# A change to a kernel

A Trainium2 kernel in raw Bass. Each change is traced through the code before it is run; then its result is given, and at the end why.

## The inputs

From the reference program:

~~~python
kernel_name = 'mk_flamingo_gated_d2_seqx_r4_d0dbe0'
~~~

The reference program's inputs, by name, type and shape:

~~~text
x: float32 [4, 512, 512]
ctx_512: float32 [4, 512, 128]
g_xattn: float32 [2]
g_ffn: float32 [2]
L0_ffn_w_gate: float32 [512, 8]
L0_ffn_w_gate_up: float32 [8, 512, 512]
L0_ffn_w_down: float32 [8, 256, 512]
L0_ffn_w_sh_gate_up: float32 [512, 2048]
L0_ffn_w_sh_down: float32 [1024, 512]
L1_ffn_gate_w: float32 [512, 32]
L1_ffn_wg: float32 [32, 512, 192]
L1_ffn_wu: float32 [32, 512, 192]
L1_ffn_wd: float32 [32, 192, 512]
L1_ffn_sg: float32 [512, 384]
L1_ffn_su: float32 [512, 384]
L1_ffn_sd: float32 [384, 512]
~~~

## The kernel

This version passes the check below. Parts that the changes do not touch are left out, as marked.

~~~python
from contextlib import ExitStack
import concourse.bass as bass
from concourse import mybir
ALU = mybir.AluOpType
ACT = mybir.ActivationFunctionType
AX = mybir.AxisListType
F32 = mybir.dt.float32
F32R = mybir.dt.float32r
I32 = mybir.dt.int32
P = 128
B, S, H = 4, 512, 512
TOK = B * S
TT = TOK // P
TPB = S // P
QH, KVH = 32, 8
D = H // QH
G = QH // KVH
KVD = KVH * D
EPS = 1e-5
UNITS = B * KVH
# ... lines 21 to 34 left out
RING_ORDER = [entry for k in range(KVH) for entry in ring_order(k)]
RING_BANK = {entry: i % 3 for i, entry in enumerate(RING_ORDER)}
RING_BANK[RING_ORDER[-1]] = 1
def make_attention(nc, layer, t):
    x = t["x"]
    with ExitStack() as ctx:
        def sb(name, shape, dt=F32):
            return ctx.enter_context(nc.sbuf_tensor(f"{name}_{layer}", shape, dt))
        def sem(name):
            return t["sem"]("attn_" + name)
        score_ps = ctx.enter_context(nc.psum_tensor(f"score_ps_{layer}", [P, 2, 2, S], F32))
        ring_ps = ctx.enter_context(nc.psum_tensor(f"ring_ps_{layer}", [P, 3, S], F32))
        out_ps = ctx.enter_context(nc.psum_tensor(f"out_ps_{layer}", [P, S], F32))
        xh = sb("xh", [P, TPB, 2, KVH, PAIR])
        ctx_tok = sb("ctx_tok", [P, TT, KVD])
        ctx_T = sb("ctx_T", [P, 2, TOK])
        k_hi, k_lo = sb("k_hi", [P, 2, TOK], F32R), sb("k_lo", [P, 2, TOK], F32R)
        v_ones = sb("v_ones", [P, RING, TPB, 32])
        stats, mean_var, rstd, minus_half = t["stats"], t["mean_var"], t["rstd"], t["minus_half"]
        gate_raw = sb("gate_raw", [P, 2])
        gate = t["gates"]
        q_raw = sb("q_raw", [P, 2, S])
        q_hi, q_lo = sb("q_hi", [P, 2, 2, S], F32R), sb("q_lo", [P, 2, 2, S], F32R)
        no_max = sb("no_max", [P // 4, 2, S])
        q_turned = sb("q_turned", [P, RING, 2, S], F32R)
        k_turned = sb("k_turned", [P, RING, S], F32R)
        maxima = sb("maxima", [P, 2, TPB, G])
        max_parts = sb("max_parts", [P, 2, TPB, 2 * G], F32R)
        max_rows = sb("max_rows", [2 * G, 2, S], F32R)
        probs = sb("probs", [P, 2, 2, 2, S])
# ... lines 65 to 72 stand in the diff
        q_turns, q_copied, q_hi_made, q_split = sem("q_turns"), sem("q_copied"), sem("q_hi_made"), sem("q_split")
        placed = [sem("placed_even"), sem("placed_odd")]
        max_scored, max_taken = sem("max_scored"), sem("max_taken")
        max_hi, max_split, max_turned, max_copied = sem("max_hi"), sem("max_split"), sem("max_turned"), sem("max_copied")
        max_placed = [sem("max_placed_even"), sem("max_placed_odd")]
# ... lines 78 to 87 stand in the diff
                step(B, k)
        def stage(b, k, lag):
            if isinstance(b, int) and not 0 <= b * KVH + k - lag < UNITS:
                return None
            return b * KVH + (k - lag)
        def batch_head(b, k, lag):
            return b + (k - lag) // KVH, (k - lag) % KVH
        def past(b, k, n):
            return not isinstance(b, int) or b * KVH + k >= n
        def turn_of(b, k):
            if k % 2 == 0 or (isinstance(b, int) and b == B):
                return None
            return b * (KVH // 2) + (k + 3) // 2
        def max_place(b, k, i):
            lag, n = LAG_MAX - (i + AHEAD) // SLOTS, (i + AHEAD) % SLOTS
            return lag, n, stage(b, k, lag)
        def ring(k, what, i=0):
            return ring_ps[:, RING_BANK[k, what, i], :]
# ... lines 106 to 126 stand in the diff
                    sp.nop(nofuse=True)
                if past(b, k, 2):
                    sp.wait_ge(placed[k % 2], b * (16 * PLACES * KVH // 2) + 16 * PLACES * (k // 2))
                    sp.nop(nofuse=True)
                half, rows = k // 4, slice((k % 4) * PAIR, (k % 4 + 1) * PAIR)
                for part, src in ((0, k_hi), (1, k_lo), (2, k_hi)):
                    sp.dma_start(k_turned[part:P:4, k, :].bitcast(F32), src[rows, half, bass.ds(b * S, S)].bitcast(F32)
                                 ).then_inc(placed[k % 2], 16)
                sp.dma_start(q_turned[3:P:4, k, :, :].bitcast(F32), no_max[:]).then_inc(placed[k % 2], 16)
                sp.wait_ge(q_split, b * (KVH // 2) + (2 * (k // 4) + 2))
                sp.nop(nofuse=True)
                for part, src in ((0, q_hi), (1, q_hi), (2, q_lo)):
                    sp.dma_start(q_turned[part:P:4, k, :, :].bitcast(F32), src[rows, half, :, :].bitcast(F32)
                                 ).then_inc(placed[k % 2], 16)
            def place_max(b, k):
                if (u := stage(b, k, LAG_NEG)) is None:
# ... lines 143 to 146 left out
                    sp.dma_start(q_turned[3 + 4 * part:P:64, slot, :, :].bitcast(F32),
                                 max_rows[part * G:(part + 1) * G, par, :].bitcast(F32)).then_inc(max_placed[par], 16)
            def step(b, k):
# ... lines 150 to 156 stand in the diff
            pool.memset(no_max[:], 0.0).then_inc(filled, 1)
            pool.memset(k_turned[:].bitcast(F32), -1.0).then_inc(filled, 1)
            pool.memset(v_ones[:], 0.0).then_inc(pool_set, 1)
# ... lines 160 to 162 left out
            def root(b, n=0):
                tiles = slice(b * TPB, (b + 1) * TPB)
                pool.wait_ge(ln_var, n + b + 1)
                pool.tensor_tensor(out=rstd[:, tiles], in0=mean_var[:, tiles, 1], in1=minus_half[:, tiles], op=ALU.pow
                                   ).then_inc(ln_rstd, 1)
            def put_v(b, k):
# ... lines 169 to 171 left out
                if past(b, k, LAG_MAX + RING):
                    pool.wait_ge(pv_done, TPB * u + (TPB - TPB * RING))
                    pool.nop(nofuse=True)
                pool.tensor_copy(v_ones[:, (k - LAG_MAX) % RING, :, 0:D], ctx_tok[:, bass.ds(bb * TPB, TPB), g * D:(g + 1) * D]
                                 ).then_inc(v_ready, 1)
            def split_max(b, k):
# ... lines 178 to 181 left out
                if past(b, k, LAG_NEG + 2):
                    pool.wait_ge(max_turned, u + (-1))
                pool.nop(nofuse=True)
                pool.tensor_copy(max_parts[:, par, :, 0:G], maxima[:, par, :, :]).then_inc(max_hi, 1)
                pool.wait_ge(max_hi, u + 1)
                pool.nop(nofuse=True)
                pool.tensor_tensor(out=max_parts[:, par, :, G:2 * G], in0=maxima[:, par, :, :],
                                   in1=max_parts[:, par, :, 0:G].bitcast(F32), op=ALU.subtract).then_inc(max_split, 1)
            def split_q(b, k):
                if (turn := turn_of(b, k)) is None:
# ... lines 192 to 197 stand in the diff
                        pool.nop(nofuse=True)
                pool.nop(nofuse=True)
                pool.tensor_copy(q_hi[:, half, pair, :], q_raw[:, pair, :]).then_inc(q_hi_made, 1)
                pool.wait_ge(q_hi_made, turn + 1)
                pool.nop(nofuse=True)
                pool.tensor_tensor(out=q_lo[:, half, pair, :], in0=q_raw[:, pair, :], in1=q_hi[:, half, pair, :].bitcast(F32),
                                   op=ALU.subtract).then_inc(q_split, 1)
            def add_x(b, k):
                if (u := stage(b, k, LAG_OUT)) is None:
                    return
                bb, g = batch_head(b, k, LAG_OUT)
                xu = x[:, bass.ds(bb * TPB, TPB), g * (G * D):(g + 1) * (G * D)]
                pool.wait_ge(out_read, u + 1)
                pool.nop(nofuse=True)
                pool.tensor_tensor(out=xu, in0=xu, in1=scaled[:].rearrange("p (c h) d -> p c (h d)", c=TPB), op=ALU.add
# ... lines 213 to 225 stand in the diff
                put_v(b, k)
                split_q(b, k)
# ... lines 228 to 234 stand in the diff
            def ring_bank_free(b, k, what, i=0):
                at = RING_ORDER.index((k, what, i))
                for back in range(1, len(RING_ORDER)):
                    k0, what, i = RING_ORDER[at - back]
                    if RING_BANK[k0, what, i] != RING_BANK[RING_ORDER[at]]:
                        continue
                    b0, k0 = (b, k0) if back <= at else (b, k0 - KVH)
                    if isinstance(b0, int) and b0 * KVH + k0 < -KVH:
                        return
                    if what == "max":
                        _, n, u = max_place(b0, k0, i)
                        if u is not None:
                            return pe.wait_ge(max_taken, SLOTS * u + n + 1)
                    elif what == "neg":
                        if (u := stage(b0, k0, LAG_NEG)) is not None:
                            return pe.wait_ge(max_copied, u + 1)
                    elif what == "out":
                        if (u := stage(b0, k0, LAG_OUT)) is not None:
                            return pe.wait_ge(out_read, u + 1)
                    elif not isinstance(b0, int) or -3 <= b0 * KVH + k0 < UNITS:
                        return pe.wait_ge(q_copied, b0 * (KVH // 2) + (k0 + 3) // 2 + 1)
            def turn_q(b, k):
                if (turn := turn_of(b, k)) is None:
                    return
                pe.wait_ge(ln_done, b * TPB + (TPB if k < 4 else 2 * TPB))
# ... lines 260 to 264 left out
                mm.then_inc(q_turns, 1)
# ... lines 266 to 284 left out
            def score_for_max(b, k, i):
# ... lines 286 to 290 left out
                if n == 0:
                    pe.wait_ge(placed[par], 16 * PLACES * ((u + 2 - par) // 2) if isinstance(u, int) else
                               b * (16 * PLACES * KVH // 2) + 16 * PLACES * ((k - lag) // 2 + 1))
# ... lines 294 to 297 left out
            def score_for_exp(b, k, c, pair, a):
# ... lines 299 to 305 left out
                if a == 1 and (past(b, k, lag + 1) or n >= 2):
# ... lines 307 to 312 left out
            def probs_times_v(b, k, c):
                if (u := stage(b, k, LAG_EXP)) is None:
                    return
                if c == 0:
                    pe.wait_ge(v_ready, u + 1)
                    if past(b, k, LAG_EXP + 1):
# ... lines 319 to 326 left out
            def step(b, k):
                for d in range(SLOTS // 2):
                    c, pair = d // 2, d % 2
                    score_for_max(b, k, 2 * d)
                    score_for_exp(b, k, c + 1, pair, 1)
                    score_for_exp(b, k, c + 1, pair, 0)
                    score_for_max(b, k, 2 * d + 1)
                    if pair == 1:
                        probs_times_v(b, k, c)
                    if d == TURN_NEG_AT:
                        turn_max(b, k)
                    if d == TURN_Q_AT:
# ... lines 339 to 351 stand in the diff
                    return
                act.wait_ge(q_turns, turn + 1)
                if past(b, k, 1):
                    act.wait_ge(q_split, turn + (-1))
                act.activation(q_raw[:, (k + 3) // 2 % 2, :], ring(k, "q"), ACT.Copy).then_inc(q_copied, 1)
            def copy_max(b, k):
                if (u := stage(b, k, LAG_NEG)) is None:
                    return
                par = (k - LAG_NEG) % 2
                act.wait_ge(max_turned, u + 1)
                if past(b, k, LAG_NEG + 2):
                    act.wait_ge(max_placed[par], 16 * u + (0 if par == 0 else -16))
                act.activation(max_rows[:, par, :], ring(k, "neg")[0:2 * G, :], ACT.Copy).then_inc(max_copied, 1)
            def exp(b, k, c, pair):
# ... lines 366 to 368 left out
                if past(b, k, LAG_EXP + 1) or c >= 2:
# ... lines 370 to 372 left out
            def copy_out(b, k):
# ... lines 374 to 376 left out
                if past(b, k, LAG_OUT + 1):
                    act.wait_ge(out_turned, u + 0)
                act.activation(out_rows[:], out_ps[:], ACT.Copy).then_inc(out_copied, 1)
            def step(b, k):
                for n in range(2 * TPB):
                    exp(b, k, n // 2, n % 2)
                    if n == COPY_OUT_AT:
                        copy_out(b, k)
                    if n == COPY_NEG_AT:
# ... lines 386 to 402 stand in the diff
                dve.tensor_scalar(var, var, EPS, None, ALU.add).then_inc(ln_var, 1)
            def normalize(b, c):
                tile = slice(b * TPB + c, b * TPB + c + 1) if isinstance(b, int) else bass.ds(b * TPB + c, 1)
                dve.tensor_scalar(xh[:, c, :, :, :].rearrange("p a u e -> p u a e"),
# ... lines 407 to 431 stand in the diff
                    return
                par, c, h = (k - lag) % 2, n // G, n % G
                if n == 0 and past(b, k, lag + 2):
# ... lines 435 to 438 left out
            def scale_out(b, k):
# ... lines 440 to 445 left out
                if past(b, k, LAG_OUT + 1):
                    dve.wait_ge(x_added, u + 0)
# ... lines 448 to 467 stand in the diff
SOFT_SEMS = ("gathered_a", "gathered_b", "accumulated_a", "accumulated_b")
def make_ffn(nc, layer, t):
# ... lines 470 to 479 left out
    EVERY, DOWN = (4 * HC, 0) if layer == 0 else (3, TPB * FC)
# ... lines 481 to 484 left out
    with ExitStack() as ctx:
        def sb(name, shape, dt=F32):
            return ctx.enter_context(nc.sbuf_tensor(f"{name}_f{layer}", shape, dt))
        def sem(name):
            return t["sem"]("ffn_" + name)
        def soft_sem(name):
            return t["soft_sems"][layer][name]
        def dram(name, shape, dt=F32):
            return nc.dram_tensor(f"{name}_f{layer}", shape, dt, kind="Internal").ap()
        bank = ctx.enter_context(nc.psum_tensor(f"bank_f{layer}", [P, 8, 512], F32))
        xh_rows = dram("xh_rows", (ROWS, H))
        acc_rows = t["out"] if layer == 1 else dram("acc_rows", (ROWS, H))
        sched_dram = dram("sched_dram", (P, 3), I32)
        stats, mean_var, rstd, minus_half = t["stats"], t["mean_var"], t["rstd"], t["minus_half"]
        with ExitStack() as first_use:
            xh = first_use.enter_context(nc.sbuf_tensor(f"xh_f{layer}", [P, 2, TPB, H], F32))
        x_parts = sb("x_parts", [P, 2, HC, S], F32R)
        w_router = sb("w_router", [P, HC, E])
        logits_T = sb("logits_T", [E, S])
        logits = sb("logits", [P, TT, E])
        with ExitStack() as first_use:
            first_use.enter_context(nc.sbuf_tensor(f"w_gu_even_f{layer}", [P, HC, 2 * F], F32))
            slot_hot = first_use.enter_context(nc.sbuf_tensor(f"slot_hot_f{layer}", [P, HOTS, P], F32R))
            tile_hot = first_use.enter_context(nc.sbuf_tensor(f"tile_hot_f{layer}", [P, HOTS, 3, P], F32R))
# ... lines 509 to 527 left out
        ones_e, before, before_n = sb("ones_e", [P, E]), sb("before", [P, E]), sb("before_n", [P, E])
# ... lines 529 to 534 left out
        if layer == 1:
            w_sh_down = sb("w_sh_down", [P, FC, H])
        with ExitStack() as first_use:
            def sb_first(name, shape):
                return first_use.enter_context(nc.sbuf_tensor(f"{name}_f{layer}", shape, F32))
            w_sh_gate, w_sh_up = sb_first("w_sh_gate", [P, HC, FS]), sb_first("w_sh_up", [P, HC, FS])
            if layer == 0:
                w_sh_down = sb_first("w_sh_down", [P, FC, H])
            xT = sb_first("xT", [P, HC, TOK])
            silu_T, h_T = sb_first("silu_T", [P, NBK, S]), sb_first("h_T", [P, FC, S])
            w_sh_parts = first_use.enter_context(nc.sbuf_tensor(f"w_sh_parts_f{layer}", [P, 2, 2, HC, P], F32R))
# ... lines 546 to 549 left out
        ln_stats, ln_var, ln_rstd, ln_done = sem("ln_stats"), sem("ln_var"), sem("ln_rstd"), sem("ln_done")
        weights_in, spare_stored, const_set = (sem(n) for n in ("weights_in", "spare_stored", "const_set"))
        router_in = sem("router_in")
        xh_stored = [sem("xh_stored_even"), sem("xh_stored_odd")]
        xt_turned, xt_copied, lT_done, lT_copied, l_turned, logits_in = (sem(n) for n in
            ("xt_turned", "xt_copied", "lT_done", "lT_copied", "l_turned", "logits_in"))
        shifted, activated, chain = sem("shifted"), sem("activated"), sem("chain")
        mask_ready, ranked, ranks_read, y0_added = sem("mask_ready"), sem("ranked"), sem("ranks_read"), sem("y0_added")
        sched_ready, sched_out, sched_in = sem("sched_ready"), sem("sched_out"), sem("sched_in")
        places_ready, slot_hot_made, tile_hot_made, hot_used = (sem(n) for n in
            ("places_ready", "slot_hot_made", "tile_hot_made", "hot_used"))
        table_ready = sem("table_ready")
        gu_done, silu_done, h_done, y_done, y_read = (sem(n) for n in ("gu_done", "silu_done", "h_done", "y_done", "y_read"))
        acc_set, expert_w = sem("acc_set"), sem("expert_w")
        in_cols, gathered, xg_turned, xg_copied = sem("in_cols"), [soft_sem("gathered_a"), soft_sem("gathered_b")], sem("xg_turned"), sem("xg_copied")
        egu_done, esilu_done, eh_done, eh_turned, eh_copied, ey_done, ey_copied = (sem(n) for n in
            ("egu_done", "esilu_done", "eh_done", "eh_turned", "eh_copied", "ey_done", "ey_copied"))
        gu_hi_done, gu_split, dn_hi_done, dn_split, xg_hi, eh_hi = (sem(n) for n in
            ("gu_hi_done", "gu_split", "dn_hi_done", "dn_split", "xg_hi", "eh_hi"))
        sx_hi, sx_split, sw_hi, sw_split = sem("sx_hi"), sem("sx_split"), sem("sw_hi"), sem("sw_split")
        gate_done = sem("gate_done")
        out_cols = sem("out_cols")
# ... lines 572 to 577 left out
        def _(sp):
# ... lines 579 to 601 left out
            sp.dma_start(acc_rows[0:S, :].rearrange("(n p) d -> p n d", p=P), x[:, 0:TPB, :]).then_inc(acc_set, 16)
# ... lines 603 to 626 left out
        def _(pool):
            pool.wait_ge(ln_var, 1)
            pool.tensor_tensor(out=rstd[:, TT - TPB:TT], in0=mean_var[:, TT - TPB:TT, 1], in1=minus_half[:, TT - TPB:TT],
                               op=ALU.pow).then_inc(ln_rstd, 1)
# ... lines 631 to 697 left out
            def step(i, half, others=None):
                if others is None:
                    others = others_landed(i - 2)
                pool.wait_ge(xg_turned, i + 3)
                gather(i + 4, half)
                scatter(i - 2, half, others)
# ... lines 704 to 723 left out
        def _(pe):
# ... lines 725 to 871 left out
            def step(i, half):
                e_down, e_next = expert_of(i - 2), expert_of(i + 1)
                turn_h(i - 1, 1 - half)
                turn_x(i + 2, half)
                down(i - 2, half, e_down)
                gate_up(i + 1, 1 - half, e_next)
# ... lines 878 to 903 left out
        def _(act):
# ... lines 905 to 934 left out
            def shared_x_hi(g):
                act.wait_ge(gu_done, g * FC)
                act.activation(x_parts[:, 0, :, :], xT[:, :, g * S:(g + 1) * S], ACT.Copy).then_inc(sx_hi, 1)
# ... lines 938 to 1007 left out
            def step(i, half):
                late = split_of(i - 1)
                with act.If(late != 0):
                    gu_hi(late, 1)
                silu(i, half)
                h_hi(i - 1, 1 - half)
                x_hi(i + 2, half)
                e = split_of(i)
                with act.If(e != 0):
                    gu_hi(e, 0)
                y_out(i - 2, half)
                with act.If(late != 0):
                    dn_hi(late)
# ... lines 1021 to 1051 left out
        def _(dve):
            def normalize(i):
                if i >= 2 * TPB:
                    dve.wait_ge(xt_turned, i - 2 * TPB + 1)
                    dve.wait_ge(xh_stored[i // TPB % 2], 16 * (i // (2 * TPB)))
                if i == TT - TPB:
                    dve.wait_ge(ln_rstd, 1)
                dve.tensor_scalar(xh[:, (i // TPB) % 2, i % TPB, :], x[:, i, :], mean_var[:, i, 0:1], rstd[:, i:i + 1],
                                  ALU.subtract, ALU.mult).then_inc(ln_done, 1)
# ... lines 1061 to 1063 left out
            for i in last:
                dve.bn_stats(stats[:, i, :], x[:, i, :]).then_inc(ln_stats, 1)
            dve.wait_ge(ln_stats, TPB)
            for i in last:
                dve.bn_aggr(mean_var[:, i, :], stats[:, i, :]).then_inc(ln_stats, 1)
            dve.wait_ge(ln_stats, 2 * TPB)
# ... lines 1070 to 1084 left out
            if layer == 0:
                dve.wait_ge(logits_in, B)
                then(dve.tensor_reduce(stat1[:], logits[:], AX.X, ALU.max))
                dve.tensor_tensor(above[:], logits[:], over_e(stat1), ALU.subtract).then_inc(shifted, 1)
# ... lines 1089 to 1148 left out
            def experts_ended():
                then(dve.tensor_copy(ends_i[:], ends_f[:]))
                then(dve.tensor_scalar(before[:], ends_f[:], tile_f[:, 0:1], None, ALU.is_le))
                then(dve.tensor_tensor(before_n[:], before[:], tiles_f[:], ALU.mult))
                then(dve.tensor_reduce(ncol[:, 0:1], before[:], AX.X, ALU.add))
                then(dve.tensor_reduce(ncol[:, 1:2], before_n[:], AX.X, ALU.add))
            def next_expert():
                then(dve.tensor_scalar(next_e[:], ncol[:, 0:1], 1.0, None, ALU.add))
                then(dve.tensor_scalar(has_next[:], next_e[:], float(E), None, ALU.is_lt))
                then(dve.tensor_tensor(next_e[:], next_e[:], has_next[:], ALU.mult))
                then(dve.tensor_tensor(has_next[:], ncol[:, 1:2], tile_f[:], ALU.is_equal))
            def schedule_of():
                then(dve.tensor_tensor(sched_f[:, 1:2], next_e[:], has_next[:], ALU.mult))
                then(dve.tensor_scalar(sched_f[:, 0:1], ncol[:, 0:1], float(E - 1), None, ALU.min))
                then(dve.tensor_scalar(turns_i[:, 0:1], ends_i[:, E - 1:E], 1, None, ALU.logical_shift_right))
                then(dve.tensor_scalar(turns_i[:, 1:2], turns_i[:, 0:1], 2.0, -1.0, ALU.mult, ALU.add))
                then(dve.tensor_scalar(turns_i[:, 2:3], turns_i[:, 0:1], 2.0, -2.0, ALU.mult, ALU.add))
            def turn_counts():
                then(dve.tensor_scalar(turns_i[:, 3:4], turns_i[:, 0:1], -1.0, None, ALU.add))
                then(dve.tensor_scalar(turns_i[:, 3:4], turns_i[:, 3:4], 1, None, ALU.logical_shift_right))
                then(dve.tensor_scalar(turns_i[:, 4:5], turns_i[:, 0:1], 1, 1, ALU.bitwise_and, ALU.bitwise_xor))
                then(dve.tensor_scalar(turns_i[:, 5:6], turns_i[:, 0:1], 2.0, -4.0, ALU.mult, ALU.add))
            def last_tokens():
                then(dve.tensor_scalar(first_to[:], cum_t[:, :, TT - 1], float(P), None, ALU.min))
                then(dve.tensor_scalar(last_from[:], tiles_f[:], float(P), float(-P), ALU.mult, ALU.add))
                then(dve.tensor_tensor(total_t[:], cum_t[:], over_t(last_from), ALU.is_le))
                then(dve.tensor_reduce(last_from[:], total_t[:], AX.X, ALU.add))
            def first_tokens():
                then(dve.tensor_tensor(total_t[:], cum_t[:], over_t(first_to), ALU.is_lt))
                then(dve.tensor_scalar(meets[:], first_to[:], float(P), float(TT), ALU.is_lt, ALU.mult))
                then(dve.tensor_reduce(first_to[:], total_t[:], AX.X, ALU.add))
                then(dve.tensor_tensor(first_to[:], first_to[:], meets[:], ALU.add))
            def experts_meet():
                then(dve.tensor_tensor(meets[:, 0:E - 1], first_to[:, 1:E], last_from[:, 0:E - 1], ALU.is_ge))
                then(dve.tensor_copy(meets[:, E - 1:E], ones_e[:, 0:1]))
                then(dve.scalar_tensor_tensor(meets[:], ends_f[:], tile_f[:, 0:1], meets[:], ALU.is_equal, ALU.mult))
                then(dve.tensor_reduce(has_next[:], meets[:], AX.X, ALU.add))
            def landing_counts():
                then(dve.tensor_scalar(sched_i[:, 2:3], tile_f[:], 1.0, None, ALU.add))
                then(dve.tensor_scalar(sched_i[:, 2:3], sched_i[:, 2:3], 1, None, ALU.logical_shift_right))
                then(dve.scalar_tensor_tensor(next_e[:], sched_i[:, 2:3], -1.0, has_next[:], ALU.add, ALU.add))
                then(dve.tensor_scalar(sched_i[:, 2:3], next_e[:], 16.0, 16.0, ALU.mult, ALU.max))
                dve.tensor_copy(sched_i[:, 0:2], sched_f[:]).then_inc(sched_ready, 1)
            def tile_one_hot(n):
# ... lines 1193 to 1195 left out
                dve.scalar_tensor_tensor(tile_hot[:, n % HOTS, :, :], count_f[:, None, :].to_broadcast([P, 3, P]),
                                         tile_of[:, i, k:k + 1],
                                         entry[:, i, k, :, None].bitcast(F32).to_broadcast([P, 3, P]),
# ... lines 1199 to 1204 left out
            def shared_x_lo(g):
                dve.wait_ge(sx_hi, g)
                dve.tensor_tensor(x_parts[:, 1, :, :], xT[:, :, g * S:(g + 1) * S], x_parts[:, 0, :, :].bitcast(F32),
                                  ALU.subtract).then_inc(sx_split, 1)
            def shared_w_lo(n, o):
                f = n % FC
                dve.wait_ge(sw_hi, 2 * (n - FC) + o + 1)
                dve.tensor_tensor(w_sh_parts[:, o, 1, :, :], (w_sh_up if o else w_sh_gate)[:, :, f * P:(f + 1) * P],
                                  w_sh_parts[:, o, 0, :, :].bitcast(F32), ALU.subtract).then_inc(sw_split, 1)
# ... lines 1214 to 1216 left out
            def gu_lo(e, piece):
                dve.wait_ge(gu_hi_done, 2 * e + (piece + 1))
                par = e % 2 if isinstance(e, int) else dve.snap(e % 2)
                rows = slice(piece * HC // 2, (piece + 1) * HC // 2)
                parts = w_gu_parts[:, bass.ds(par, 1), :, rows, :].rearrange("p a s d f -> p (a s) (d f)")
                dve.tensor_tensor(parts[:, 1, :], w_gu[:, bass.ds(par, 1), rows, :].rearrange("p a d f -> p (a d f)"),
                                  parts[:, 0, :].bitcast(F32), ALU.subtract).then_inc(gu_split, 1)
            def finish_table():
                dve.wait_ge(hot_used, PAIRS)
                part = tmp[:].rearrange("p t e -> p (t e)")[:, 0:P]
                then(dve.scalar_tensor_tensor(part, bank[:, TABLE_BANK, 0:P], 0.5, spare_f[:].to_broadcast([P, P]),
# ... lines 1228 to 1242 left out
            for n in range(FC, B * FC):
# ... lines 1244 to 1265 left out
                for c in range(TPB):
# ... lines 1267 to 1270 left out
                    dve.wait_ge(y_done, TPB * g + c + 1)
                    if c == 0:
# ... lines 1273 to 1282 stand in the diff
                return dve.value_load(sched[0:1, bass.ds(i, 1), 1:2].rearrange("a i c -> a (i c)"), min_val=0, max_val=E - 1)
            def dn_lo(e):
                dve.wait_ge(dn_hi_done, e + 1)
                par = e % 2 if isinstance(e, int) else dve.snap(e % 2)
                parts = w_dn_parts[:, bass.ds(par, 1), :, :, :].rearrange("p a s f h -> p (a s) (f h)")
                dve.tensor_tensor(parts[:, 1, :], w_dn[:, bass.ds(par, 1), :, :].rearrange("p a f h -> p (a f h)"),
                                  parts[:, 0, :].bitcast(F32), ALU.subtract).then_inc(dn_split, 1)
            def x_lo(i, half):
                dve.wait_ge(xg_hi, i + 1)
                rows_in(i + 2, half)
                dve.tensor_tensor(xg_T[:, half, 1, :, :].rearrange("p d m -> p (d m)"), bank[:, 6, :],
                                  xg_T[:, half, 0, :, :].rearrange("p d m -> p (d m)").bitcast(F32), ALU.subtract
                                  ).then_inc(xg_copied, 1)
            def h_lo(i, half):
                dve.wait_ge(eh_hi, i + 1)
                dve.tensor_tensor(hg_T[:, half, 1, :, :].rearrange("p f m -> p (f m)"), bank[0:FW, 7, 0:FK * P],
                                  hg_T[:, half, 0, :, :].rearrange("p f m -> p (f m)").bitcast(F32), ALU.subtract
                                  ).then_inc(eh_copied, 1)
            def times_up(i, half):
                dve.wait_ge(esilu_done, i + 1)
                if not isinstance(i, int) or i >= 2:
                    dve.wait_ge(eh_turned, i + (-1))
                dve.tensor_tensor(h_tok[:, half, :], silu_g[:, half, :], bank[:, half, F:2 * F], ALU.mult).then_inc(eh_done, 1)
            def step(i, half):
                late = split_of(i - 1)
                with dve.If(late != 0):
                    gu_lo(late, 1)
                times_up(i, half)
                h_lo(i - 1, 1 - half)
                x_lo(i + 2, half)
                e = split_of(i)
                with dve.If(e != 0):
                    gu_lo(e, 0)
                with dve.If(late != 0):
                    dn_lo(late)
# ... lines 1318 to 1333 left out
            step(2, 0)
            with dve.Fori(1, turns) as turn:
                step(turn * 2 + 1, 1)
                step(turn * 2 + 2, 0)
            h_lo(turns * 2, 0)
    return acc_rows
INPUTS = ["x", "ctx_512", "g_xattn", "g_ffn",
          "L0_ffn_w_gate", "L0_ffn_w_gate_up", "L0_ffn_w_down", "L0_ffn_w_sh_gate_up", "L0_ffn_w_sh_down",
          "L1_ffn_gate_w", "L1_ffn_wg", "L1_ffn_wu", "L1_ffn_wd", "L1_ffn_sg", "L1_ffn_su", "L1_ffn_sd"]
def build_program(nc, arg, out):
    with ExitStack() as ctx:
        x = ctx.enter_context(nc.sbuf_tensor("x_res", [P, TT, H], F32))
        ident = ctx.enter_context(nc.sbuf_tensor("ident", [P, P], F32))
        ident_r = ctx.enter_context(nc.sbuf_tensor("ident_r", [P, P], F32R))
        gates = ctx.enter_context(nc.sbuf_tensor("gates", [P, 2], F32))
        stats = ctx.enter_context(nc.sbuf_tensor("stats", [P, TT, 6], F32))
        mean_var = ctx.enter_context(nc.sbuf_tensor("mean_var", [P, TT, 2], F32))
        rstd = ctx.enter_context(nc.sbuf_tensor("rstd", [P, TT], F32))
        minus_half = ctx.enter_context(nc.sbuf_tensor("minus_half", [P, TT], F32))
        ident_made = ctx.enter_context(nc.semaphore("ident_made"))
        soft_sems = [{name: ctx.enter_context(nc.semaphore(f"{name}_{layer}")) for name in SOFT_SEMS}
                     for layer in range(2)]
        sems = {}
        def sem(name):
            if name not in sems:
                sems[name] = ctx.enter_context(nc.semaphore(name))
            return sems[name]
# ... lines 1361 to 1371 left out
        shared = {"sem": sem, "soft_sems": soft_sems, "x": x, "ident": ident, "ident_r": ident_r, "gates": gates,
                  "stats": stats, "mean_var": mean_var, "rstd": rstd, "minus_half": minus_half,
                  "ctx": arg["ctx_512"], "ctx_T": arg["ctx_T"], "g_xattn": arg["g_xattn"], "g_ffn": arg["g_ffn"],
# ... lines 1375 to 1410 left out
~~~

## The check

Each version is built for the chip and then run in the instruction-level simulator with its race detector on. The run must end, and the outputs must be finite and agree with the reference within bounds. A version can fail by a data race, a semaphore race, a deadlock, NaN or inf, wrong values, a read of memory that it has not written, or a refusal by the build. The simulator fills memory that was never written with NaN and refuses most reads of bytes that still belong to an earlier tile.

## Change 1, to the kernel above

~~~diff
--- before.py
+++ after.py
@@ -65,8 +65,9 @@
         out_rows = sb("out_rows", [P, S])
         recip = sb("recip", [P, SLOTS])
         scaled = sb("scaled", [P, SLOTS, D])
-        ctx_loaded, ctx_T_loaded, gate_loaded = sem("ctx_loaded"), sem("ctx_T_loaded"), sem("gate_loaded")
-        x_loaded = [sem(f"x_loaded_{b}") for b in range(B)]
+        ctx_loaded, gate_loaded = sem("ctx_loaded"), sem("gate_loaded")
+        ctx_T_loaded = [sem(f"ctx_T_loaded_{b}") for b in range(B)]
+        x_first, x_loaded = [sem(f"x_first_{c}") for c in range(TPB)], [sem(f"x_loaded_{b}") for b in range(B)]
         ln_stats, ln_var, ln_rstd, ln_done = sem("ln_stats"), sem("ln_var"), sem("ln_rstd"), sem("ln_done")
         gate_ready, pool_set, filled = sem("gate_ready"), sem("pool_set"), sem("filled")
         k_hi_made, k_lo_made, v_gated, v_ready = sem("k_hi_made"), sem("k_lo_made"), sem("v_gated"), sem("v_ready")
@@ -78,10 +79,8 @@
         scored, exped, pv_done = sem("scored"), sem("exped"), sem("pv_done")
         out_copied, out_turned = sem("out_copied"), sem("out_turned")
         recip_ready, out_read, x_added = sem("recip_ready"), sem("out_read"), sem("x_added")
-        def steps(eng, step):
-            for k in range(KVH):
-                step(0, k)
-            with eng.Fori(1, B) as b:
+        def steps(step):
+            for b in range(B):
                 for k in range(KVH):
                     step(b, k)
             for k in range(LAG_OUT):
@@ -106,21 +105,23 @@
         block = ctx.enter_context(nc.Block())
         @block.sync
         def _(sp):
+            def load_ctx_T(b):
+                sp.dma_start(ctx_T[:, :, b * S:(b + 1) * S], t["ctx_T"][:, :, b * S:(b + 1) * S]).then_inc(ctx_T_loaded[b], 16)
             def load_x(b):
                 sp.dma_start(x[:, b * TPB:(b + 1) * TPB, :],
                              t["x_rows"][b * S:(b + 1) * S, :].rearrange("(n p) d -> p n d", p=P)).then_inc(x_loaded[b], 16)
-            load_x(0)
-            sp.dma_start(ctx_T[:], t["ctx_T"]).then_inc(ctx_T_loaded, 16)
-            for i, g in enumerate((t["g_xattn"], t["g_ffn"])):
-                sp.dma_start(gate_raw[:, i:i + 1], g[layer:layer + 1].rearrange("(a n) -> a n", a=1).to_broadcast([P, 1])
-                             ).then_inc(gate_loaded, 16)
-            sp.dma_start(ctx_tok[:], t["ctx"].rearrange("b (n p) d -> p (b n) d", p=P)).then_inc(ctx_loaded, 16)
-            for b in range(1, B):
-                load_x(b)
+            for c in range(TPB):
+                sp.dma_start(x[:, c, :], t["x_rows"][c * P:(c + 1) * P, :]).then_inc(x_first[c], 16)
+            for b in range(B):
+                load_ctx_T(b)
+                if b == 0:
+                    sp.dma_start(ctx_tok[:], t["ctx"].rearrange("b (n p) d -> p (b n) d", p=P)).then_inc(ctx_loaded, 16)
+                else:
+                    load_x(b)
             def place(b, k):
                 if stage(b, k, 0) is None:
                     return
-                sp.wait_ge(k_lo_made, b + 1)
+                sp.wait_ge(k_lo_made, 2 * b + 2)
                 sp.nop(nofuse=True)
                 if past(b, k, RING):
                     sp.wait_ge(scored, b * (2 * TPB * KVH) + 2 * TPB * (k - RING + 1))
@@ -150,7 +151,7 @@
                 place(b, k)
                 place_max(b, k)
             sp.wait_ge(filled, 2)
-            steps(sp, step)
+            steps(step)
         @block.gpsimd
         def _(pool):
             pool.memset(minus_half[:], -0.5).then_inc(pool_set, 1)
@@ -192,6 +193,8 @@
                     return
                 pair, half = (k + 3) // 2 % 2, (k + 3) // 4 % 2
                 pool.wait_ge(q_copied, turn + 1)
+                if turn == 2:
+                    pool.wait_ge(q_split, 2)
                 if past(b, k, 5):
                     for par in range(2):
                         pool.wait_ge(placed[par], b * (16 * PLACES * KVH // 2) + 32 * PLACES * ((k + 3) // 4 - 1))
@@ -213,13 +216,12 @@
                                    ).then_inc(x_added, 1)
             root(0)
             split_q(-1, 5)
-            split_q(-1, 7)
             pool.wait_ge(ctx_loaded, 16)
             pool.wait_ge(gate_ready, 1)
             pool.tensor_scalar(ctx_tok[:], ctx_tok[:], gate[:, 0:1], None, ALU.mult).then_inc(v_gated, 1)
             def step(b, k):
-                if isinstance(b, int) and b == 0 and 0 < k < B:
-                    root(k)
+                if k == 2 and b < B - 1:
+                    root(b + 1)
                 split_max(b, k)
                 if isinstance(b, int) and b == 0 and k == LAG_MAX:
                     pool.wait_ge(v_gated, 1)
@@ -228,7 +230,7 @@
                 add_x(b, k)
                 if isinstance(b, int) and b == B and k >= 1:
                     root(k - 1, B)
-            steps(pool, step)
+            steps(step)
         @block.tensor
         def _(pe):
             ident, ident_r = t["ident"], t["ident_r"]
@@ -339,13 +341,16 @@
                         turn_q(b, k)
                     if d == TURN_OUT_AT:
                         turn_out(b, k)
-            steps(pe, step)
+            steps(step)
         @block.scalar
         def _(act):
+            for i, g in enumerate((t["g_xattn"], t["g_ffn"])):
+                act.dma_start(gate_raw[:, i:i + 1], g[layer:layer + 1].rearrange("(a n) -> a n", a=1).to_broadcast([P, 1])
+                              ).then_inc(gate_loaded, 16)
             act.wait_ge(gate_loaded, 32)
             act.activation(gate[:], gate_raw[:], ACT.Tanh).then_inc(gate_ready, 1)
-            act.wait_ge(ctx_T_loaded, 16)
-            for b in range(B):
+            def round_k(b):
+                act.wait_ge(ctx_T_loaded[b], 16)
                 act.activation(k_hi[:, :, b * S:(b + 1) * S], ctx_T[:, :, b * S:(b + 1) * S], ACT.Copy).then_inc(k_hi_made, 1)
             def copy_q(b, k):
                 if (turn := turn_of(b, k)) is None:
@@ -386,17 +391,20 @@
                         copy_max(b, k)
                     if n == COPY_Q_AT:
                         copy_q(b, k)
+            round_k(0)
             copy_q(-1, 5)
             copy_q(-1, 7)
-            steps(act, step)
+            for b in range(1, B):
+                round_k(b)
+            steps(step)
         @block.vector
         def _(dve):
-            def moments(b, n=0):
-                tiles = range(b * TPB, (b + 1) * TPB)
-                for i in tiles:
-                    dve.bn_stats(stats[:, i, :], x[:, i, :]).then_inc(ln_stats, 1)
+            def moments_of_tile(b, c):
+                i = b * TPB + c
+                dve.bn_stats(stats[:, i, :], x[:, i, :]).then_inc(ln_stats, 1)
+            def moments_of_batch(b, n=0):
                 dve.wait_ge(ln_stats, 2 * TPB * (n + b) + TPB)
-                for i in tiles:
+                for i in range(b * TPB, (b + 1) * TPB):
                     dve.bn_aggr(mean_var[:, i, :], stats[:, i, :]).then_inc(ln_stats, 1)
                 dve.wait_ge(ln_stats, 2 * TPB * (n + b) + 2 * TPB)
                 var = mean_var[:, b * TPB:(b + 1) * TPB, 1]
@@ -407,25 +415,43 @@
                                   x[:, tile, :].rearrange("p t (u a e) -> p (t u) a e", u=KVH, a=2),
                                   mean_var[:, tile, 0:1].rearrange("p a o -> p (a o)"), rstd[:, tile],
                                   ALU.subtract, ALU.mult).then_inc(ln_done, 1)
-            def next_batch(b, n):
+            def next_batch(b, k, n):
                 c, rest = divmod(n, 4)
-                if rest:
-                    return
-                if c == 0:
-                    dve.wait_ge(ln_rstd, B)
-                    dve.wait_ge(q_turns, b * (KVH // 2) + KVH // 2)
-                normalize(b + 1 if isinstance(b, int) else (b + 1) % B, c)
-            def split_k(b):
+                if b + 1 >= B or rest:
+                    return
+                if k == 1:
+                    if c == 0:
+                        dve.wait_ge(x_loaded[b + 1], 16)
+                    moments_of_tile(b + 1, c)
+                elif k == 2 and c == 0:
+                    moments_of_batch(b + 1)
+                elif k == 3 and c < 2:
+                    split_k(b + 1, c)
+                elif k == KVH // 2:
+                    if c == 0:
+                        dve.wait_ge(ln_rstd, b + 2)
+                        dve.wait_ge(q_turns, b * (KVH // 2) + KVH // 2)
+                    normalize(b + 1, c)
+            def split_k(b, half):
                 dve.wait_ge(k_hi_made, b + 1)
                 cols = slice(b * S, (b + 1) * S)
-                dve.tensor_tensor(k_lo[:, :, cols], ctx_T[:, :, cols], k_hi[:, :, cols].bitcast(F32), ALU.subtract
+                dve.tensor_tensor(k_lo[:, half, cols], ctx_T[:, half, cols], k_hi[:, half, cols].bitcast(F32), ALU.subtract
                                   ).then_inc(k_lo_made, 1)
-            dve.wait_ge(x_loaded[0], 16)
-            moments(0)
+            def split_second_q():
+                dve.wait_ge(q_copied, 2)
+                dve.tensor_copy(q_hi[:, 0, 1, :], q_raw[:, 1, :]).then_inc(q_hi_made, 1)
+                dve.wait_ge(q_hi_made, 2)
+                dve.tensor_tensor(q_lo[:, 0, 1, :], q_raw[:, 1, :], q_hi[:, 0, 1, :].bitcast(F32), ALU.subtract).then_inc(q_split, 1)
+            for c in range(TPB):
+                dve.wait_ge(x_first[c], 16)
+                moments_of_tile(0, c)
+            moments_of_batch(0)
             dve.wait_ge(ln_rstd, 1)
             for c in range(TPB):
                 normalize(0, c)
-            split_k(0)
+            for half in range(2):
+                split_k(0, half)
+            split_second_q()
             def take_max(b, k, i):
                 lag, n, u = max_place(b, k, i)
                 if u is None:
@@ -448,20 +474,17 @@
                 dve.tensor_tensor(scaled[:], turned_out[:, :, 0:D],
                                   recip[:, :, None].to_broadcast([P, SLOTS, D]), ALU.mult).then_inc(out_read, 1)
             def step(b, k):
-                if isinstance(b, int) and b == 0 and 0 < k < B:
-                    dve.wait_ge(x_loaded[k], 16)
-                    moments(k)
-                    split_k(k)
-                if isinstance(b, int) and b == B and k >= 1:
+                if b == B and k >= 1:
                     dve.wait_ge(x_added, KVH * k)
-                    moments(k - 1, B)
+                    for c in range(TPB):
+                        moments_of_tile(k - 1, c)
+                    moments_of_batch(k - 1, B)
                 for n in range(SLOTS):
                     take_max(b, k, n)
                     if n == SCALE_AT:
                         scale_out(b, k)
-                    if k == KVH // 2:
-                        next_batch(b, n)
-            steps(dve, step)
+                    next_batch(b, k, n)
+            steps(step)
             dve.wait_ge(x_added, UNITS)
 SCHED = P + 8
 PRODUCTS = ((0, 0), (0, 1), (1, 0))
@@ -1273,10 +1296,22 @@
                         dve.wait_ge(y_read, TPB * g)
                     xc = x[:, g * TPB + c, :]
                     dve.scalar_tensor_tensor(xc, bank[:, 6 + c % 2, :], gate[:, 0:1], xc, ALU.mult, ALU.add).then_inc(y_read, 1)
-                    if g == 1:
-                        (experts_ended, next_expert, schedule_of, turn_counts)[c]()
-                    if g == 2:
-                        (last_tokens, first_tokens, experts_meet, landing_counts)[c]()
+                    if (g, c) == (1, 0):
+                        experts_ended()
+                    if (g, c) == (1, 1):
+                        next_expert()
+                    if (g, c) == (1, 2):
+                        schedule_of()
+                    if (g, c) == (1, 3):
+                        turn_counts()
+                    if (g, c) == (2, 0):
+                        last_tokens()
+                    if (g, c) == (2, 1):
+                        first_tokens()
+                    if (g, c) == (2, 2):
+                        experts_meet()
+                    if (g, c) == (2, 3):
+                        landing_counts()
                     if c + 1 == TPB and g + 1 < B:
                         tile_one_hots(used + DOWN + HOTS // 2)
             def split_of(i):
~~~

### Trace

1. The diff in its order, without judgement.
 - Semaphores: `ctx_T_loaded` becomes four, and `x_first` adds four.
 - `steps` loses `eng.Fori`; `b` is now a Python int from 0 to 3, then `step(B, k)`.
 - SP: batch 0 of `x` is loaded in four DMAs, `ctx_T` per batch; `place` waits `k_lo_made` at `2 * b + 2`.
 - Pool: `split_q` gains `if turn == 2: pool.wait_ge(q_split, 2)`; `split_q(-1, 7)` goes; `root(b + 1)` moves to k == 2 of each batch.
 - ACT: takes the gate DMAs; `round_k(0)`, two `copy_q`, then `round_k(1..3)`.
 - DVE: moments per tile, `next_batch(b, k, n)`, `split_k` by halves, new `split_second_q` on `q_hi`, `q_lo`, `q_hi_made`, `q_split`.
 - FFN: the tuple calls become `if (g, c) == ...` calls.

2. Loads. `x_first[c]` receives one DMA and is awaited at 16 before `moments_of_tile(0, c)`. `load_ctx_T(b)` has its own semaphore, awaited by `round_k(b)`; `split_k` reads the same `ctx_T` columns after `k_hi_made >= b + 1`, so the load is ordered through ACT. `load_x(b)` for b = 1..3 is awaited at k == 1 of batch b - 1. `gate_loaded` gets two DMAs and is awaited only at 32, the full count. These close.

3. `k_lo_made`: each batch gives two increments, both from DVE, so batch b ends at `2 * b + 2`. With b = 0 the count is 2, with b = 2 it is 6, with b = 3 it is 8. `split_k(b + 1, c)` runs at n = 0 and n = 4 of k == 3. The wait in `place` agrees.

4. Moments. Batch 1: four `bn_stats` at k = 1 raise `ln_stats` from 8 to 12, and `moments_of_batch(1)` waits 2\*4\*1 + 4 = 12, then 16. Batch 3 waits 28 and 32. In the tail, n = B gives 36 first. `root(b + 1)` waits `ln_var >= b + 2`. The counts agree. Could Pool at k == 2 block DVE before it reaches n = 0? Pool has finished its k == 1 work by then; the lag constants are left out, so no cycle can be formed from the printed lines.

5. The turns of q. `turn_of(-1, 5)` is -4 + 4 = 0; `turn_of(-1, 7)` is -4 + 5 = 1. Turn 0 stays on Pool, turn 1 moves to DVE. The places agree: turn 1 has pair 10 // 2 % 2 = 1 and half 10 // 4 % 2 = 0, which are the indices in `split_second_q`. The operands are SBUF tensors on VectorE, and the subtraction's second input is fp32 by bitcast; all start at partition 0. The values are right.

6. Are the two engines' increments of `q_hi_made` ordered? Pool runs `pool.wait_ge(q_copied, turn + 1)` at 1, copies, increments, then `pool.wait_ge(q_hi_made, turn + 1)` at 1. DVE runs `dve.wait_ge(q_copied, 2)`, copies, increments, then waits 2. For DVE's increment to come after Pool's wait, `q_copied = 2` would have to depend on Pool's turn 0. It is made by `copy_q(-1, 7)`, whose Pool wait stands under `past(b, k, 1)`: -8 + 7 = -1, so it is skipped. ACT is held there only by `q_turns >= 2`.

7. PE could supply the order instead. `turn_q(-1, 7)` waits `ln_done` at -4 + 8 = 4, and the printed `ring_bank_free` waits for a q entry use `q_copied`, not `q_hi_made` or `q_split`. DVE's earlier waits are `ln_rstd >= 1` and `k_hi_made >= 1`; `root(0)` stands before Pool's `split_q`, so `ln_rstd` carries nothing about it. No printed edge orders Pool's first split against DVE's.

8. Consequence. Pool's `wait_ge(q_hi_made, 1)` can be met by DVE's increment for turn 1, while Pool's copy into `q_hi[:, 0, 0, :]` is unfinished. The Trainium skill's GPSIMD page says that completion gates whatever waits on an instruction's semaphore, not the next Pool instruction, so this wait is what has to order the copy before the subtraction. The wait no longer identifies its increment. Even when Pool's increment arrives first, DVE's is unordered with that wait.

9. `q_split` has the same shape. `copy_q(0, 1)` is turn 2 and waits `turn + (-1)` = 1, in order to overwrite `q_raw[:, 0, :]`, which Pool's turn 0 reads. By the bare count, DVE's increment for turn 1 could supply that 1; the printed lines do not settle whether ACT already knows both increments through `q_turns >= 3`. The new `turn == 2` wait at 2 orders Pool's later increments behind both, so turns 2 and up close; it comes too late for turn 0. SP's wait at 2 needs both increments and is sound.

10. The last batch. `next_batch` returns when `b + 1 >= B`, so DVE normalizes 4 tiles at the start and 4 in each of b = 0, 1, 2: `ln_done` reaches 16. `turn_of` is unchanged and returns None only for even k or b == B. At b = 3, k = 5 it gives 12 + 4 = 16, not None, so `turn_q` reaches `pe.wait_ge(ln_done, b * TPB + (TPB if k < 4 else 2 * TPB))` with 12 + 8 = 20. The old loop met this by normalizing `(b + 1) % B`. No printed line gives the missing four, and `step(B, k)` normalizes nothing. PE hangs there on every schedule.

11. The middle trip b = 1, k = 5: PE waits 4 + 8 = 12; DVE has 4 + 4 + 4 = 12 after k == 4. This is sound, so the hang is confined to b = 3.

12. FFN hunk: the same eight functions run at the same (g, c). ACT's round order, `round_k(1..3)` after both `copy_q`, keeps `k_hi_made` counts in order. Seven more semaphores are added; the growth is small.

13. Two faults remain. The hang is certain but lies in the last batch. The shared `q_hi_made` is met in the prologue, and its lack of order is structural, whatever the timing. With the race detector on, the forecast is a semaphore race at the first split, with the hang at `ln_done >= 20` as the close second should the detector let the early waits through.

Verdict before the run: it fails with a semaphore race (chance of passing: 3 in 100).

### Result

The version failed with a semaphore race.

~~~text
SemaphoreRace: DVE (I-5324) increments semaphore 136:attn_q_hi_made from 1 to 2 and is not ordered after Pool (I-661)'s wait for it >= 1, which can be met by Pool (I-659) (incremented it to 1) and also by this update: on hardware the wait may pass after either.
~~~

## Trying a fix

Step 6 found it: DVE (I-5324) is turn 1's `q_hi_made` increment, Pool (I-661) turn 0's wait, I-659 its copy. Waiting on `q_split` orders DVE behind both and closes step 9. Step 10's hang is mended by dropping turns 16 and 17, with their bank wait.

~~~diff
--- before.py
+++ after.py
@@ -95,5 +95,5 @@
             return not isinstance(b, int) or b * KVH + k >= n
         def turn_of(b, k):
-            if k % 2 == 0 or (isinstance(b, int) and b == B):
+            if k % 2 == 0 or b * KVH + k + 3 >= UNITS:
                 return None
             return b * (KVH // 2) + (k + 3) // 2
@@ -254,5 +254,5 @@
                         if (u := stage(b0, k0, LAG_OUT)) is not None:
                             return pe.wait_ge(out_read, u + 1)
-                    elif not isinstance(b0, int) or -3 <= b0 * KVH + k0 < UNITS:
+                    elif not isinstance(b0, int) or -3 <= b0 * KVH + k0 < UNITS - 3:
                         return pe.wait_ge(q_copied, b0 * (KVH // 2) + (k0 + 3) // 2 + 1)
             def turn_q(b, k):
@@ -440,4 +440,5 @@
             def split_second_q():
                 dve.wait_ge(q_copied, 2)
+                dve.wait_ge(q_split, 1)
                 dve.tensor_copy(q_hi[:, 0, 1, :], q_raw[:, 1, :]).then_inc(q_hi_made, 1)
                 dve.wait_ge(q_hi_made, 2)
~~~

Pool raises `q_split` only after its `q_hi_made` wait, so both DVE increments are ordered. Turn 0 needs nothing later from DVE, so no cycle forms. SP's last `q_split` wait is 16, met by turns 0 to 15; PE's `ln_done` wait ends at 16. Where a dropped turn held a bank, `ring_bank_free` goes on to an older entry. Left-out uses of turns 16 and 17 remain the main risk. Chance of passing: 84 in 100.

The patched version passed the check.

The pass bears out the one added wait, on `q_split`; the patched version was not run on a chip. The patch cures the shared count but adds more order than needed: DVE's copy now starts only after Pool's first split, so the two splits no longer overlap. A separate count for DVE's copy alone would leave `q_split` shared by Pool and DVE. A wait for `q_hi_made` at 1 before that copy and one for `q_split` at 1 before DVE's subtraction would also meet the rule, and would leave the copy unordered with Pool's subtraction; this was not run. Dropping turns 16 and 17 was not tested alone, and the pass rules out a hang from it.

## Why change 1 failed

The rule is that an increment not counted by a wait, but which could also meet it, must be ordered after that wait or after the increments it counted. Before the change, Pool's one queue made both. Chip harm is unclear: the Trainium skill's GPSIMD page reports a stale read across different cores' partitions, and Pool's copy and subtraction both start at partition 0. Early overwriting of `q_raw[:, 0, :]` is left open by left-out lags.

The trace in hindsight. Steps 6 and 7 decided it. Step 7 leaned on a partly left-out `turn_q`, and its list of DVE's earlier waits is incomplete: `x_first` and `ln_stats` are awaited too. Neither carries Pool's split, so its conclusion stands.

Drawn from the GPSIMD page alone, step 8 claims too much in "so this wait is what has to order the copy before the subtraction": the GPSIMD page reports a stale read for a different core's partitions, and both instructions start at partition 0, hence the same cores.

Step 1 puts `root(b + 1)` in each batch, but its guard `b < B - 1` leaves out the last one. Step 4 left a cycle through `root(b + 1)` open. The patched version keeps that placement and ended, which settles it for the simulator.

Step 10's hang was not reached by the failing run. Its sum holds: 20 awaited against 16. Turns 16 and 17 would serve units 32 and up, beyond the last unit, so the patched version can leave them out; at b = 3, k = 5, `b * KVH + k + 3 >= UNITS` is 32 >= 32.

To carry over. When one of several turns moves to another engine, check each semaphore that both engines now increment: a wait for a low count may be met by the other engine's increment unless something orders that increment after the wait or after the increments that the wait counted.
